# A change to a kernel

A Trainium2 kernel in raw Bass. Each change is traced through the code before it is run; then its result is given, and at the end why.

## The inputs

From the reference program:

~~~python
kernel_name = 'mk_recurrent_d2_jaxref_r4_f5de78'
~~~

The reference program's inputs, by name, type and shape:

~~~text
L0_attn_x: float32 [8, 512, 256]
L0_attn_w_qkv: float32 [768, 256]
L0_attn_w_swiglu: float32 [512, 256]
L0_attn_w_out: float32 [256, 256]
L0_ffn_router_w1: float32 [256, 128]
L0_ffn_router_w2: float32 [128, 16]
L0_ffn_w1: float32 [16, 256, 512]
L0_ffn_w2: float32 [16, 256, 512]
L0_ffn_w3: float32 [16, 512, 256]
L1_attn_ln_scale: float32 [256]
L1_attn_ln_bias: float32 [256]
L1_attn_wq: float32 [256, 256]
L1_attn_wk: float32 [256, 256]
L1_attn_wv: float32 [256, 256]
L1_ffn_Wr: float32 [256, 8]
L1_ffn_rb: float32 [8]
L1_ffn_W1: float32 [8, 256, 512]
L1_ffn_W2: float32 [8, 512, 256]
L1_ffn_W3: float32 [8, 256, 512]
L1_ffn_Ws1: float32 [256, 512]
L1_ffn_Ws2: float32 [512, 256]
L1_ffn_Ws3: float32 [256, 512]
~~~

## The kernel

This version passes the check below. Parts that the changes do not touch are left out, as marked.

~~~python
import numpy as np
import concourse.bass as bass
from concourse import mybir
from contextlib import ExitStack
F32 = mybir.dt.float32
F32R = mybir.dt.float32r
I32 = mybir.dt.int32
U32 = mybir.dt.uint32
ALU = mybir.AluOpType
ACT = mybir.ActivationFunctionType
AX = mybir.AxisListType
P = 128
NB, S, D = 8, 512, 256
NTOK = NB * S
T = S // P
DC = D // P
# ... lines 17 to 20 left out
E1, TOP = 8, 2
GS = 512
NG = (NTOK * TOP + E1 * (GS - 1)) // GS
NH, HD = 16, 16
# ... lines 25 to 27 left out
LN_EPS, LN1_EPS, RMS_EPS, CUM_EPS = 1e-5, 1e-6, 1.1920929e-07, 1e-6
def at(ap, i):
    names = "abcdef"[: len(ap.shape) - 1]
    inner = " ".join(names[1:])
    return ap[bass.ds(i, 1)].rearrange(f"o {names[0]} {inner} -> (o {names[0]}) {inner}")
def col(ap, i):
    names = "abcdef"[: len(ap.shape) - 2]
    inner = " ".join(names[1:])
    return ap[:, bass.ds(i, 1)].rearrange(f"p o {names[0]} {inner} -> p (o {names[0]}) {inner}")
def land(eng, k):
    eng.sem_inc(k.made, 1)
class Steps:
    def __init__(self, eng, sem, per_turn, turn):
        self.eng, self.sem, self.per_turn, self.base, self.n = eng, sem, per_turn, turn * per_turn, 0
    def step(self, ins):
        ins.then_inc(self.sem, 1)
        self.n += 1
    def wait(self, back=0):
        self.eng.wait_ge(self.sem, self.base + (self.n - back))
    def end(self):
        assert self.n == self.per_turn, (self.n, self.per_turn)
class Room:
    def __init__(self, nc, ctx, tag):
        self.nc, self.ctx, self.tag = nc, ctx, tag
    def sb(self, name, shape, dt=F32):
        return self.ctx.enter_context(self.nc.sbuf_tensor(self.tag + name, list(shape), dt))
    def banks(self, n):
        return [self.ctx.enter_context(self.nc.psum_tensor(f"{self.tag}bank{i}", [P, 512], F32)) for i in range(n)]
    def sem(self, name):
        return self.ctx.enter_context(self.nc.semaphore(self.tag + name))
# ... lines 58 to 62 left out
def normalise_stats(nc, own, k, x, stats, mean_var):
    land(nc.vector, k)
    for t in range(T):
        own.step(nc.vector.bn_stats(stats[:, t, :], x[:, t, :]))
    own.wait()
    land(nc.vector, k)
    for t in range(T):
        own.step(nc.vector.bn_aggr(mean_var[:, t, :], stats[:, t, :]))
def choose_tokens(nc, R, k):
    sb, sem = R.sb, R.sem
# ... lines 73 to 80 left out
    B = R.banks(3)
    row0_done, lgT, exp_done, listed, listedT, own_sem, nm = [sem(n) for n in ("row0_done", "lgT", "exp_done", "listed", "listedT", "dve", "nm")]
    with nc.Block() as block:
# ... lines 84 to 99 left out
        def _(dve):
# ... lines 101 to 112 left out
            src, dst = prob, prob2
            for r in range(CAP // 8):
# ... lines 115 to 120 left out
                src, dst = dst, src
# ... lines 122 to 132 left out
            for par in range(2):
                half = slice(par * CAP, (par + 1) * CAP)
                for dst, bank in ((k.slot_row, B[1]), (k.slot_share, B[2])):
                    src = bank[half, 0:P].rearrange("p (t i e) -> p i e t", i=2, e=E0)[:, par]
# ... lines 137 to 139 left out
def layer0_norm(nc, R, k, m, x_b, xn_b, f_b, w):
    sb, sem = R.sb, R.sem
    rw1, rw2 = sb("rw1", [P, DC, RH]), sb("rw2", [P, E0])
    x, xn = [sb(f"x{u}", [P, T, D]) for u in range(NB)], [sb(f"xn{u}", [P, T, D]) for u in range(2)]
    stats, mv = sb("stats", [P, T, 6]), sb("mv", [P, NB, T, 2])
    veps, rstd, small = sb("veps", [P, NB, T]), sb("rstd", [P, NB, T]), sb("small", [P, 3, NB * T])
    hT = sb("hT", [P, 2, S])
    B = R.banks(8)
    r_in, x_in, xn_out = sem("r_in"), [sem(f"x_in{u}") for u in range(2)], [sem(f"xn_out{u}") for u in range(2)]
    stats_done, veps_done, rstd_done, xn_done = [sem(n) for n in ("stats_done", "veps_done", "rstd_done", "xn_done")]
    xT_ps, xT_sb, h_ps, h_sb, lg_ps, lg_sb, r_done = [sem(n) for n in ("xT_ps", "xT_sb", "h_ps", "h_sb", "lg_ps", "lg_sb", "r_done")]
    with nc.Block() as block:
        @block.sync
        def _(sp):
            def load_x(n):
                sp.wait_ge(x_in[n % 2], 16 * (n // 2))
                sp.dma_start(x[n][:], at(x_b, n)).then_inc(x_in[n % 2], 16)
# ... lines 157 to 172 left out
        def _(pe):
# ... lines 174 to 189 left out
            def logits(n):
                pe.wait_ge(h_sb, n + 1)
                if n >= 2:
                    pe.wait_ge(lg_sb, n - 1)
                for t in range(T):
                    ins = nc.tensor.matmul(B[6 + n % 2][:, t * E0:(t + 1) * E0], hT[:, n % 2, t * P:(t + 1) * P], rw2[:], start=True, stop=True)
                ins.then_inc(lg_ps, 1)
# ... lines 197 to 241 left out
        def _(dve):
            def statistics(n):
                dve.wait_ge(x_in[n % 2], 16 * (n // 2 + 1))
                dve.wait_ge(stats_done, 2 * T * n)
                land(nc.vector, k)
                for t in range(T):
                    nc.vector.bn_stats(stats[:, t, :], x[n][:, t, :]).then_inc(stats_done, 1)
                dve.wait_ge(stats_done, 2 * T * n + T)
                land(nc.vector, k)
                for t in range(T):
                    nc.vector.bn_aggr(mv[:, n, t, :], stats[:, t, :]).then_inc(stats_done, 1)
                dve.wait_ge(stats_done, 2 * T * (n + 1))
                nc.vector.tensor_scalar(veps[:, n, :], mv[:, n, :, 1], LN_EPS, None, ALU.add).then_inc(veps_done, 1)
            def normalised(n):
                dve.wait_ge(rstd_done, n + 1)
                if n >= 2:
                    dve.wait_ge(xn_out[n % 2], 16 * (n // 2))
                    dve.wait_ge(xT_ps, n - 1)
                for t in range(T):
                    ins = nc.vector.tensor_scalar(xn[n % 2][:, t, :], x[n][:, t, :], mv[:, n, t, 0:1], rstd[:, n, t:t + 1], ALU.subtract, ALU.mult)
                ins.then_inc(xn_done, 1)
            def logits(n):
                dve.wait_ge(lg_ps, n + 1)
                nc.vector.tensor_copy(k.logits[:, :, n, :], B[6 + n % 2][:, 0:T * E0].rearrange("p (t e) -> p t e", e=E0)).then_inc(lg_sb, 1)
# ... lines 266 to 275 left out
def layer0_mix_and_experts(nc, R, k, m, xn_rows, xn_b, s0_b, f_rows, xs_g, none_rows, wsw_d, w1_d, w2_d, w3_d):
    sb, sem = R.sb, R.sem
    ST = NB * CAP // P
    small, ssq, scale = sb("small", [P, 4, 2 * T]), sb("ssq", [P, T, 2]), sb("scale", [P, T, 2])
# ... lines 280 to 284 left out
    sg, guT, s0 = sb("sg", [P, S]), sb("guT", [P, DC, S]), sb("s0", [P, T, D])
    raw = [sb(f"raw{i}", s) for i, s in enumerate(([P, DC, FF], [P, DC, FF], [P, FC, D]))]
    w1, w2 = [[[sb(f"{n}{u}{part}", [P, DC, FF], F32R) for part in ("hi", "lo")] for u in range(2)] for n in ("w1", "w2")]
    w3 = [sb("w3" + part, [P, FC, D], F32R) for part in ("hi", "lo")]
    xeT, heT = [[sb(n + part, s, F32R) for part in ("hi", "lo")] for n, s in (("xeT", [P, DC, S]), ("heT", [P, FC, S]))]
    h, sge, ye = sb("h", [P, 2, S]), sb("sge", [P, 2, S]), sb("ye", [P, ST, D])
    xg = [sb(f"xg{u}", [P, ST, D]) for u in range(2)]
    B = R.banks(8)
    GATE, VALUE, YE, QK, V, MIX = B[0], B[1], B[2:4], B[4], B[5], B[6:8]
    filled, xres_in, s0_out = sem("filled"), sem("xres_in"), sem("s0_out")
    qkv_ps, qkv_sb, ssq_done, scale_done, small_done = [sem(n) for n in ("qkv_ps", "qkv_sb", "ssq_done", "scale_done", "small_done")]
    exp_done, kv_done, sums_done, cum_ps = [sem(n) for n in ("exp_done", "kv_done", "sums_done", "cum_ps")]
    den_steps, y_done, yT_ps, yT_hi, yT_lo = [sem(n) for n in ("den_steps", "y_done", "yT_ps", "yT_hi", "yT_lo")]
    uv_ps, sg_done, gu_done, out_ps, s0_done = [sem(n) for n in ("uv_ps", "sg_done", "gu_done", "out_ps", "s0_done")]
# ... lines 299 to 302 left out
        sem(n) for n in ("xT_ps", "x_hi", "x_lo", "up_ps", "sge_done", "h_done", "h_hi", "h_lo", "ye_ps", "ye_done")]
# ... lines 304 to 316 left out
    with nc.Block() as block:
# ... lines 318 to 435 left out
        def _(act):
# ... lines 437 to 457 left out
            def gate(n, j):
                act.wait_ge(uv_ps, DC * n + j + 1)
                act.wait_ge(gu_done, DC * n + j)
                nc.scalar.activation(sg[:], MIX[0][:], ACT.Silu).then_inc(sg_done, 1)
# ... lines 462 to 478 left out
            def high_h(e, f):
# ... lines 480 to 482 left out
                nc.scalar.activation(heT[0][:, f, :], h[:, f % 2, :], ACT.Copy).then_inc(h_hi, 1)
# ... lines 484 to 491 left out
            nc.scalar.activation(wsw[0][:], raw[0][:], ACT.Copy).then_inc(yT_hi, 1)
# ... lines 493 to 517 left out
        def _(pool):
            def factors(n):
# ... lines 520 to 524 left out
                own.wait()
# ... lines 526 to 528 left out
                own.wait()
                land(pool, k)
                own.step(nc.gpsimd.tensor_scalar(s[2], s[1], RMS_EPS, None, ALU.add))
                own.wait()
                own.step(nc.gpsimd.tensor_tensor(s[3], s[2], m.half[:, 0:2 * T], ALU.pow))
                own.wait()
# ... lines 535 to 537 left out
                nc.gpsimd.tensor_tensor(scale[:, :, 1], z[:, :, 1], m.r2[:, n * T:(n + 1) * T], ALU.mult).then_inc(scale_done, 1)
                own.wait()
                own.end()
            def partial(n):
                pool.wait_ge(kv_done, T * (n + 1))
                pool.wait_ge(cum_ps, T * n)
                nc.gpsimd.tensor_tensor(sums[:, 0, :], wkv[:, 0, :], wkv[:, 1, :], ALU.add).then_inc(sums_done, 1)
                pool.wait_ge(sums_done, 2 * n + 1)
                nc.gpsimd.tensor_tensor(sums[:, 1, :], sums[:, 0, :], wkv[:, 2, :], ALU.add).then_inc(sums_done, 1)
            def fetch(e):
# ... lines 548 to 551 left out
                for t in range(ST):
                    nc.gpsimd.indirect_dma_start(xg[u][:, t, :], None, xn_rows, bass.IndirectOffsetOnAxis(k.slot_row[:, e, t:t + 1], 0)).then_inc(xg_in[u], 16)
            def combine(e):
# ... lines 555 to 557 left out
                for t in range(ST):
                    nc.gpsimd.indirect_dma_start(f_rows, bass.IndirectOffsetOnAxis(k.slot_row[:, e, t:t + 1], 0), ye[:, t, :], None,
                                                 compute_op=ALU.add).then_inc(f_out, 16)
# ... lines 561 to 576 left out
        def _(dve):
# ... lines 578 to 585 left out
            def keys_values(n):
                dve.wait_ge(cum_ps, T * n)
                dve.wait_ge(sums_done, 2 * n)
                for t in range(T):
                    dve.wait_ge(exp_done, 2 * T * n + t + 1)
                    nc.vector.scalar_tensor_tensor(wkv[:, t, D:], qkv[:, t, 2 * D:], m.r2[:, n * T + t:n * T + t + 1], wkv[:, t, 0:D],
                                                   ALU.mult, ALU.mult).then_inc(kv_done, 1)
            def divide(n, t):
                own = Steps(dve, den_steps, 3, T * n + t)
                bank, eq = MIX[t % 2], qkv[:, t, 0:D]
                dve.wait_ge(cum_ps, T * n + t + 1)
                dve.wait_ge(exp_done, 2 * T * n + T + t + 1)
                own.step(nc.vector.scalar_tensor_tensor(den[:, t % 2, :], bank[:, 0:D], CUM_EPS, eq, ALU.add, ALU.mult))
                own.wait()
                own.step(nc.vector.scalar_tensor_tensor(rec[:, t % 2, :], bank[:, 0:D], CUM_EPS, den[:, t % 2, :], ALU.add, ALU.add))
                own.wait()
                own.step(nc.vector.reciprocal(den[:, t % 2, :], rec[:, t % 2, :]))
                own.wait()
                own.end()
                if t == 0:
                    dve.wait_ge(yT_ps, n)
                nc.vector.tensor_tensor(y[:, t, :], bank[:, D:2 * D], den[:, t % 2, :], ALU.mult).then_inc(y_done, 1)
                dve.wait_ge(y_done, T * n + t + 1)
            def low_y(n):
                for ch in range(DC):
                    dve.wait_ge(yT_hi, 1 + DC * n + ch + 1)
                    nc.vector.tensor_tensor(yT[1][:, ch, :], MIX[ch][:], yT[0][:, ch, :].bitcast(F32), ALU.subtract).then_inc(yT_lo, 1)
            def gated(n, j):
                dve.wait_ge(sg_done, DC * n + j + 1)
                if j == 0:
                    dve.wait_ge(out_ps, n)
                nc.vector.tensor_tensor(guT[:, j, :], MIX[1][:], sg[:], ALU.mult).then_inc(gu_done, 1)
            def residual(n):
                dve.wait_ge(out_ps, n + 1)
                dve.wait_ge(xres_in, 16 * (n + 1))
                for i in range(2):
                    part = s0[:, 2 * i:2 * i + 2, :].rearrange("p t d -> p (t d)")
                    ins = nc.vector.tensor_tensor(part, MIX[i][:], part, ALU.add)
                ins.then_inc(s0_done, 1)
            def low_w(i, e):
                dst = (w1[e % 2], w2[e % 2], w3)[i]
                dve.wait_ge(w_hi, 3 * e + i + 1)
                nc.vector.tensor_tensor(dst[1][:], raw[i][:], dst[0][:].bitcast(F32), ALU.subtract).then_inc(w_lo, 1)
            def low_x(e):
                for c, bank in enumerate((GATE, VALUE)):
                    dve.wait_ge(x_hi, DC * e + c + 1)
                    ins = nc.vector.tensor_tensor(xeT[1][:, c, :], bank[:], xeT[0][:, c, :].bitcast(F32), ALU.subtract)
                ins.then_inc(x_lo, 1)
            def hidden(e, f):
                dve.wait_ge(sge_done, FC * e + f + 1)
                dve.wait_ge(h_lo, max(FC * e + f - 1, 0))
                nc.vector.tensor_tensor(h[:, f % 2, :], VALUE[:], sge[:, f % 2, :], ALU.mult).then_inc(h_done, 1)
            def low_h(e, f):
                dve.wait_ge(h_hi, FC * e + f + 1)
                nc.vector.tensor_tensor(heT[1][:, f, :], h[:, f % 2, :], heT[0][:, f, :].bitcast(F32), ALU.subtract).then_inc(h_lo, 1)
            dve.wait_ge(yT_hi, 1)
            nc.vector.tensor_tensor(wsw[1][:], raw[0][:], wsw[0][:].bitcast(F32), ALU.subtract).then_inc(yT_lo, 1)
            for i in range(3):
                low_w(i, 0)
            for kind, a, i in order:
                if kind == "qkv":
                    copy_qkv(a, i)
                    if a == 0 and i == T - 1:
                        low_x(0)
                elif kind == "sum":
                    divide(a, i)
                elif kind == "turn":
                    low_y(a)
                elif kind == "gates":
                    gated(a, i)
                elif kind == "out":
                    residual(a)
                elif kind == "up":
                    hidden(a, i)
                    if i == 1 and a:
                        low_w(2, a)
                    if i >= 2 and a + 1 < E0:
                        low_w(i - 2, a + 1)
                    low_h(a, i)
                elif kind == "down" and i == 0:
                    if a % 2 == 0:
                        keys_values(a // 2)
                    if a + 1 < E0:
                        low_x(a + 1)
def layer1_prepare(nc, R, k, x_b, s0_b, f0_b, x1_b, xn_b, v_b, qk_d, w):
# ... lines 671 to 876 stand in the diff
    row, scaled, biased = sb("row", [P, E1]), sb("scaled", [P, NT, E1]), sb("biased", [P, NT, E1])
    best, place = sb("best", [P, NT, 8]), sb("place", [P, NT, 8], U32)
    number, numberf = sb("number", [P, E1], I32), sb("numberf", [P, E1])
    group, groupf = sb("group", [P, NG], I32), sb("groupf", [P, NG])
    chosen = sb("chosen", [P, NT, TOP])
    hot = [sb(f"hot{i}", [P, NT, E1]) for i in range(TOP)]
    tmp, both, strict = sb("tmp", [P, NT, E1]), sb("both", [P, NT, E1]), sb("strict", [P, P])
    lg, ex, top, total = sb("lg", [P, TOP, NT]), sb("ex", [P, TOP, NT]), sb("top", [P, NT]), sb("total", [P, NT])
    run = [sb(f"run{i}", [P, NT, E1]) for i in range(2)]
    tile_total = sb("tile_total", [P, NT, E1])
    cnt, cnti, ng, ones8, upto, base = sb("cnt", [P, E1]), sb("cnti", [P, E1], I32), sb("ng", [P, E1]), sb("ones8", [P, E1]), sb("upto", [P, E1]), sb("base", [P, E1])
    past, owner, ownerf, slot = sb("past", [P, NG, E1]), sb("owner", [P, NG]), sb("ownerf", [P, NG]), sb("slot", [P, NT])
    B = R.banks(2)
    made, rb_in, exp_in, exp_done, counted, ranks, own_sem = [sem(n) for n in ("made", "rb_in", "exp_in", "exp_done", "counted", "ranks", "dve")]
    def over(ap, shape, axis):
        return ap.unsqueeze(axis).broadcast_to(shape)
    with nc.Block() as block:
        @block.sync
        def _(sp):
            sp.dma_start(row[:], rb_row).then_inc(rb_in, 16)
        @block.gpsimd
        def _(pool):
            nc.gpsimd.iota(number[:], pattern=[[1, E1]], base=0, channel_multiplier=0).then_inc(made, 1)
            nc.gpsimd.iota(group[:], pattern=[[1, NG]], base=0, channel_multiplier=0).then_inc(made, 1)
            nc.gpsimd.tensor_tensor(strict[:], k.upper[:], k.ident[:], ALU.subtract).then_inc(made, 1)
        @block.tensor
        def _(pe):
            pe.wait_ge(counted, 1)
            flat = both[:].rearrange("p n e -> p (n e)")
            nc.tensor.matmul(B[0][:, 0:NT * E1], strict[:], flat, start=True, stop=True)
            nc.tensor.matmul(B[1][:, 0:NT * E1], k.ones[:], flat, start=True, stop=True).then_inc(ranks, 1)
# ... lines 908 to 912 left out
        def _(dve):
            own = Steps(dve, own_sem, 0, 0)
            def do(ins):
                own.step(ins)
                own.wait()
# ... lines 918 to 923 left out
            do(v.tensor_scalar(scaled[:], k.logits1[:].rearrange("p b t e -> p (b t) e"), float(D) ** -0.5, None, ALU.mult))
            do(v.tensor_tensor(biased[:], scaled[:], over(row[:], [P, NT, E1], 1), ALU.add))
            for n in range(NT):
                own.step(v.max(best[:, n, :], biased[:, n, :]))
            for n in range(NT):
                own.wait(NT - 1)
                own.step(v.max_index(place[:, n, :], best[:, n, :], biased[:, n, :]))
            own.wait()
            do(v.tensor_copy(chosen[:], place[:, :, 0:TOP]))
            for i in range(TOP):
                own.step(v.tensor_tensor(hot[i][:], over(numberf[:], [P, NT, E1], 1), over(chosen[:, :, i], [P, NT, E1], 2), ALU.is_equal))
            own.wait()
            v.tensor_tensor(both[:], hot[0][:], hot[1][:], ALU.add).then_inc(counted, 1)
            for i in range(TOP):
                do(v.tensor_tensor(tmp[:], hot[i][:], scaled[:], ALU.mult))
                do(v.tensor_reduce(lg[:, i, :], tmp[:], AX.X, ALU.add))
            do(v.tensor_tensor(top[:], lg[:, 0, :], lg[:, 1, :], ALU.max))
            for i in range(TOP):
                ins = v.tensor_tensor(lg[:, i, :], lg[:, i, :], top[:], ALU.subtract)
            ins.then_inc(exp_in, 1)
            dve.wait_ge(exp_done, 1)
            do(v.tensor_tensor(total[:], ex[:, 0, :], ex[:, 1, :], ALU.add))
            do(v.reciprocal(top[:], total[:]))
            for i in range(TOP):
                own.step(v.scalar_tensor_tensor(k.weight[:, i, :], ex[:, i, :], 0.5, top[:], ALU.mult, ALU.mult))
            dve.wait_ge(ranks, 1)
            do(v.tensor_copy(tile_total[:].rearrange("p n e -> p (n e)"), B[1][:, 0:NT * E1]))
            src, step, turn = tile_total, 1, 0
            while step < NT:
# ... lines 953 to 955 left out
                src, step, turn = dst, 2 * step, turn + 1
# ... lines 957 to 974 left out
def layer1_attend_and_feed(nc, R, k, qk_v, v_v, xn_b, xs_rows, xs_g, f_rows, fs_b, own, shared):
    sb, sem = R.sb, R.sem
# ... lines 977 to 990 left out
    w3, w1, w2 = [[[sb(f"{n}{u}{part}", s, F32R) for part in ("hi", "lo")] for u in range(2)]
                  for n, s in (("w3", [P, DC, FF]), ("w1", [P, DC, FF]), ("w2", [P, FC, D]))]
    xT = [sb("xT" + part, [P, DC, GS], F32R) for part in ("hi", "lo")]
    hT = [[sb(f"hT{u}{part}", [P, FC, GS], F32R) for part in ("hi", "lo")] for u in range(2)]
# ... lines 995 to 998 left out
    q_in, v_in, m_in, k_set = [sem(f"q_in{i}") for i in range(NR)], sem("v_in"), sem("m_in"), sem("k_set")
    p1_ps, mx_done, mT_ps, mh_done, ml_done, s_ps, p_done, pv_ps, oT_sb, oT_ps, den_done, o_done, xa_done = [
        sem(n) for n in ("p1_ps", "mx_done", "mT_ps", "mh_done", "ml_done", "s_ps", "p_done", "pv_ps", "oT_sb", "oT_ps", "den_done", "o_done", "xa_done")]
    rows_out, marked, fs_out = sem("rows_out"), sem("marked"), sem("fs_out")
    w31_in, w2_in, xg_in, f_out, marks_set = [sem(n) for n in ("w31_in", "w2_in", "xg_in", "f_out", "marks_set")]
    xT_ps, x_hi, x_lo, w_hi, w31_lo, w2_lo, gate_ps, up_ps, tg_done, act_done, h_done, h_hi, h_lo, y_ps, y_done = [
        sem(n) for n in ("xT_ps", "x_hi", "x_lo", "w_hi", "w31_lo", "w2_lo", "gate_ps", "up_ps", "tg_done", "act_done", "h_done", "h_hi", "h_lo", "y_ps", "y_done")]
# ... lines 1006 to 1009 left out
    with nc.Block() as block:
        @block.sync
        def _(sp):
            def load_qk(g):
# ... lines 1014 to 1016 left out
                for s in range(2):
                    for r, l in enumerate((0, 0, 1)):
                        sp.dma_start(qa[g % NR][HALF * s + r * HD:HALF * s + (r + 1) * HD].bitcast(F32), qk_v[l][0][q][s][b]).then_inc(q_in[g % NR], 16)
                sp.wait_ge(k_set, 2 * min(g + 1, NR))
                for s in range(2):
                    for r, l in enumerate((0, 1, 0)):
                        sp.dma_start(ka[g % NR][HALF * s + r * HD:HALF * s + (r + 1) * HD].bitcast(F32), qk_v[l][1][q][s][b]).then_inc(q_in[g % NR], 16)
# ... lines 1024 to 1036 left out
            def load_w(i, v):
                if v:
                    owner = sp.value_load(k.owner[0:1, bass.ds(v - 1, 1)], min_val=0, max_val=E1 - 1)
                    sp.wait_ge(w31_lo if i < 2 else w2_lo, 2 * (v - 1) + i + 1 if i < 2 else v)
                    sp.dma_start(raw[i][:], at(own[i], owner)).then_inc((w31_in, w31_in, w2_in)[i], 16)
                else:
                    sp.dma_start(raw[i][:], shared[i]).then_inc((w31_in, w31_in, w2_in)[i], 16)
            def load_x(e):
                sp.wait_ge(xT_ps, e)
                sp.wait_ge(rows_out, min(e, NB) * TOP * T * 16)
                if e < NB:
                    sp.dma_start(xg[:, :, 0:D], at(xn_b, e)).then_inc(xg_in, 16)
                else:
                    sp.wait_ge(marks_set, e - NB)
                    sp.dma_start(xg[:], at(xs_g, e - NB)).then_inc(xg_in, 16)
            def store(e, i):
                if 0 <= e < NB:
                    sp.wait_ge(y_done, 2 * e + i + 1)
                    sp.dma_start(at(fs_b, e)[:, 2 * i:2 * i + 2, :], y[:, 2 * i:2 * i + 2, :]).then_inc(fs_out, 16)
# ... lines 1056 to 1276 left out
        def _(act):
# ... lines 1278 to 1306 left out
            def weighted(e, i):
# ... lines 1308 to 1314 left out
                for t in (2 * i, 2 * i + 1):
                    scale = weight[x % 4][:, t:t + 1] if x >= 0 else 0.5
# ... lines 1317 to 1451 left out
def finish(nc, R, k, fs_b, x1_b, out_b):
    sb, sem = R.sb, R.sem
    fs, x1 = [[sb(f"{n}{u}", [P, T, D]) for u in range(2)] for n in ("fs", "x1")]
    g, s2, y = [[sb(f"{n}{u}", [P, T, D]) for u in range(2)] for n in ("g", "s2", "y")]
    in_ = [sem("in0"), sem("in1")]
    g_done, s2_done, y_done = [sem(n) for n in ("g_done", "s2_done", "y_done")]
    y_out = [sem("y_out0"), sem("y_out1")]
    def flat(ap):
        return ap.rearrange("p t d -> p (t d)")
# ... lines 1461 to 1498 left out
    k.ident, k.ones, k.upper = R.sb("ident", [P, P]), R.sb("ones", [P, P]), R.sb("upper", [P, P])
    k.pad, k.token = R.sb("pad", [P, T, ROW]), R.sb("token", [P, NT], I32)
    k.logits = R.sb("logits", [P, T, NB, E0])
    k.slot_row, k.slot_share = R.sb("slot_row", [P, E0, NB * CAP // P], U32), R.sb("slot_share", [P, E0, NB * CAP // P])
    k.weight, k.slot1, k.owner = R.sb("weight", [P, TOP, NT]), R.sb("slot1", [P, NB, TOP, T], U32), R.sb("owner", [P, NG], I32)
    k.logits1 = R.sb("logits1", [P, NB, T, E1])
# ... lines 1505 to 1520 left out
def build(nc, a, out, phases=9):
# ... lines 1522 to 1528 left out
    xn0, s0, f0 = scratch("xn0", [NTOK, D]), scratch("s0", [NTOK, D]), scratch("f0", [NTOK, D])
    fs1, x1 = scratch("fs1", [NTOK + S, D]), scratch("x1", [NTOK, D])
# ... lines 1531 to 1534 left out
    with ExitStack() as whole:
        constants(nc, Room(nc, whole, "c_"), k)
        with ExitStack() as stage:
            m = Constants()
            R = Room(nc, stage, "m0_")
            m.wqkv, m.wout, m.xnT = R.sb("wqkv", [P, DC, 3 * D]), R.sb("wout", [P, DC, D]), R.sb("xnT", [P, DC, NTOK])
            m.r2, m.r2sq, m.r2neg, m.half = [R.sb(n, [P, NT]) for n in ("r2", "r2sq", "r2neg", "half")]
            m.w_in, m.zeroed = R.sem("w_in"), R.sem("zeroed")
# ... lines 1543 to 1551 left out
        k.xa_all = Room(nc, whole, "x_").sb("xa_all", [P, NB, T, D])
        if phases < 3:
            return
        lnw, lnb = a["ln_scale"], a["ln_bias"]
        weights = {n: chunked(a[n]) for n in ("wq", "wk", "wv", "Wr", "Ws1", "Ws3", "Ws2")}
        weights.update(lnw=lnw.rearrange("(c p) -> p c", p=P), lnb=lnb.rearrange("(c p) -> p c", p=P),
                       lnw_row=lnw.partition_broadcast(P), lnb_row=lnb.partition_broadcast(P))
# ... lines 1559 to 1594 left out
~~~

## The check

Each version is built for the chip and then run in the instruction-level simulator with its race detector on. The run must end, and the outputs must be finite and agree with the reference within bounds. A version can fail by a data race, a semaphore race, a deadlock, NaN or inf, wrong values, a read of memory that it has not written, or a refusal by the build. The simulator fills memory that was never written with NaN and refuses most reads of bytes that still belong to an earlier tile.

## Change 1, to the kernel above

~~~diff
--- before.py
+++ after.py
@@ -671,206 +671,279 @@
     sb, sem = R.sb, R.sem
     wq, wk, wv, wr = sb("wq", [P, DC, D]), sb("wk", [P, DC, D]), sb("wv", [P, DC, D]), sb("wr", [P, DC, E1])
     lnw, lnb, lnw_row, lnb_row = sb("lnw", [P, DC]), sb("lnb", [P, DC]), sb("lnw_row", [P, D]), sb("lnb_row", [P, D])
-    x, s0, f0, g = sb("x", [P, T, D]), sb("s0", [P, T, D]), sb("f0", [P, T, D]), sb("g", [P, T, D])
-    stats, mv, veps, rstd = sb("stats", [P, T, 6]), sb("mv", [P, T, 2]), sb("veps", [P, T]), sb("rstd", [P, T])
+    x, s0, f0, g, x1, xn, xa = [[sb(f"{n}{u}", [P, T, D]) for u in range(2)] for n in ("x", "s0", "f0", "g", "x1", "xn", "xa")]
+    xas = sb("xas", [P, T, D])
+    stats, mv, veps, rstd = sb("stats", [P, T, 6]), sb("mv", [P, 2, T, 2]), sb("veps", [P, T]), sb("rstd", [P, T])
     half, small, ra = sb("half", [P, T]), sb("small", [P, 3, T]), sb("ra", [P, T])
-    xn, xa, xas = sb("xn", [P, T, D]), sb("xa", [P, T, D]), sb("xas", [P, T, D])
-    xnT, xaT = sb("xnT", [P, DC, S]), sb("xaT", [P, DC, S])
-    hi, lo = sb("hi", [P, 2, S], F32R), sb("lo", [P, 2, S], F32R)
-    v = sb("v", [P, T, NH, 2 * HD])
+    xnT, xaT = [[sb(f"{n}{u}", [P, DC, S]) for u in range(2)] for n in ("xnT", "xaT")]
+    hi, lo = sb("hi", [P, 2 * DC, S], F32R), sb("lo", [P, 2 * DC, S], F32R)
+    v = [sb(f"v{u}", [P, T, NH, 2 * HD]) for u in range(2)]
     B = R.banks(8)
-    x1 = sb("x1", [P, T, D])
-    w_in, x_in, x1_out, xn_out, v_out = [sem(n) for n in ("w_in", "x_in", "x1_out", "xn_out", "v_out")]
-    part_out = [sem("part_out0"), sem("part_out1")]
-    (g_done, sg0_done, x1_done, veps_done, rstd_done, ra_done, xn_done, xa_done, xas_done, xall_done, tr_ps, tr_sb, lg_ps, lg_sb, v_set, v_ps, v_sb,
-     qk_ps, hi_done, lo_done, dve1, pool1) = [
-        sem(n) for n in ("g_done", "sg0_done", "x1_done", "veps_done", "rstd_done", "ra_done", "xn_done", "xa_done", "xas_done", "xall_done", "tr_ps", "tr_sb",
-                         "lg_ps", "lg_sb", "v_set", "v_ps", "v_sb", "qk_ps", "hi_done", "lo_done", "dve1", "pool1")]
-    def turns(eng, turn):
-        turn(0, None)
-        with eng.Fori(0, NB - 1) as b:
-            turn(b + 1, b)
-        turn(None, NB - 1)
+    NE = 2 * DC + 1
+    w_in = sem("w_in")
+    x_in, x1_out, xn_out, v_out, part_out = [[sem(f"{n}{u}") for u in range(2)] for n in ("x_in", "x1_out", "xn_out", "v_out", "part_out")]
+    (g_done, sg_done, x1_done, stats_done, veps_done, rstd_done, small_done, ra_done, xn_done, xa_done, xas_done, xall_done, tr_ps, tr_sb, ring_ps, hi_done, ring_free,
+     v_set, v_ps, v_sb) = [
+        sem(n) for n in ("g_done", "sg_done", "x1_done", "stats_done", "veps_done", "rstd_done", "small_done", "ra_done", "xn_done", "xa_done", "xas_done", "xall_done",
+                         "tr_ps", "tr_sb", "ring_ps", "hi_done", "ring_free", "v_set", "v_ps", "v_sb")]
     def flat(ap):
         return ap.rearrange("p t d -> p (t d)")
+    def entry(n, i):
+        return NE * n + i
     with nc.Block() as block:
         @block.sync
         def _(sp):
-            loads = [(wq, w["wq"]), (wk, w["wk"]), (wv, w["wv"]), (wr, w["Wr"]),
-                     (lnw, w["lnw"]), (lnb, w["lnb"]), (lnw_row, w["lnw_row"]), (lnb_row, w["lnb_row"])]
             def load_x(n):
-                for buf, src in ((x, x_b), (s0, s0_b), (f0, f0_b)):
-                    sp.dma_start(buf[:], at(src, n)).then_inc(x_in, 16)
-            LAST = NB - 1
+                u = n % 2
+                if n >= 2:
+                    sp.wait_ge(x1_done, n - 1)
+                for buf, src in ((f0, f0_b), (s0, s0_b), (x, x_b)):
+                    sp.dma_start(buf[u][:], at(src, n)).then_inc(x_in[u], 16)
+            def store_rows(n):
+                sp.wait_ge(x1_done, n + 1)
+                sp.dma_start(at(x1_b, n), x1[n % 2][:]).then_inc(x1_out[n % 2], 16)
+                sp.wait_ge(xn_done, n + 1)
+                sp.dma_start(at(xn_b, n), xn[n % 2][:]).then_inc(xn_out[n % 2], 16)
+            def store_parts(n):
+                for i in range(2 * DC):
+                    sp.wait_ge(hi_done, 2 * DC * n + i + 1)
+                    sp.dma_start(at(qk_d[i], n), hi[:, i, :].bitcast(F32)).then_inc(part_out[i % 2], 16)
+                    sp.wait_ge(ring_free, entry(n, i) + 1)
+                    sp.dma_start(at(qk_d[2 * DC + i], n), lo[:, i, :].bitcast(F32)).then_inc(part_out[i % 2], 16)
+                sp.wait_ge(v_sb, 2 * (n + 1))
+                sp.dma_start(at(v_b, n), v[n % 2][:].rearrange("p t h d -> p t (h d)")).then_inc(v_out[n % 2], 16)
             load_x(0)
+            load_x(1)
             with nc.allow_non_contiguous_dma(reason="two columns of layer norm weights"):
-                for buf, src in loads:
-                    sp.dma_start(buf[:], src).then_inc(w_in, 16)
-            def turn(n, c):
-                if c is not None:
-                    for i in range(2 * DC):
-                        u = i % 2
-                        sp.wait_ge(hi_done, 2 * DC * c + i + 1)
-                        sp.dma_start(at(qk_d[i], c), hi[:, u, :].bitcast(F32)).then_inc(part_out[u], 16)
-                        sp.wait_ge(lo_done, 2 * DC * c + i + 1)
-                        sp.dma_start(at(qk_d[2 * DC + i], c), lo[:, u, :].bitcast(F32)).then_inc(part_out[u], 16)
-                    sp.wait_ge(v_sb, T * (c + 1))
-                    sp.dma_start(at(v_b, c), v[:].rearrange("p t h d -> p t (h d)")).then_inc(v_out, 16)
-                if n is not None:
-                    sp.wait_ge(x1_done, n + 1)
-                    sp.dma_start(at(x1_b, n), x1[:]).then_inc(x1_out, 16)
-                    sp.wait_ge(xn_done, n + 1)
-                    sp.dma_start(at(xn_b, n), xn[:]).then_inc(xn_out, 16)
-                    if not (isinstance(n, int) and n == LAST):
-                        load_x(n + 1)
-            turn(0, None)
-            with sp.Fori(0, NB - 2) as b:
-                turn(b + 1, b)
-            turn(LAST, LAST - 1)
-            turn(None, NB - 1)
-            sp.wait_ge(x1_out, 16 * NB)
-            sp.wait_ge(xn_out, 16 * NB)
-            sp.wait_ge(v_out, 16 * NB)
+                for buf, name in ((wq, "wq"), (wk, "wk"), (wv, "wv"), (wr, "Wr"), (lnw, "lnw"), (lnb, "lnb"), (lnw_row, "lnw_row"), (lnb_row, "lnb_row")):
+                    sp.dma_start(buf[:], w[name]).then_inc(w_in, 16)
+            store_rows(0)
+            load_x(2)
+            for n in range(NB):
+                if n + 1 < NB:
+                    store_rows(n + 1)
+                if n + 3 < NB:
+                    load_x(n + 3)
+                store_parts(n)
             for u in range(2):
-                sp.wait_ge(part_out[u], 4 * 16 * NB)
+                sp.wait_ge(x1_out[u], 16 * NB // 2)
+                sp.wait_ge(xn_out[u], 16 * NB // 2)
+                sp.wait_ge(v_out[u], 16 * NB // 2)
+                sp.wait_ge(part_out[u], 2 * DC * 16 * NB)
         @block.tensor
         def _(pe):
-            def transposed(src, waits, count):
-                pe.wait_ge(*waits)
-                pe.wait_ge(tr_sb, count)
+            def transposed(n, i):
+                pe.wait_ge((xn_done, xa_done)[i], n + 1)
+                if n:
+                    pe.wait_ge(tr_sb, 2 * (n - 1) + i + 1)
                 for ch in range(DC):
                     for t in range(T):
-                        ins = nc.tensor.transpose(B[ch][:, t * P:(t + 1) * P], src[:, t, ch * P:(ch + 1) * P], k.ident[:])
+                        ins = nc.tensor.transpose(B[2 * i + ch][:, t * P:(t + 1) * P], (xn, xa)[i][n % 2][:, t, ch * P:(ch + 1) * P], k.ident[:])
                 ins.then_inc(tr_ps, 1)
-            def turn(n, c):
-                if c is not None:
-                    pe.wait_ge(w_in, 8 * 16)
-                    pe.wait_ge(tr_sb, 2 * (c + 1))
-                    pe.wait_ge(v_sb, T * c)
-                    for t in range(T):
-                        for ch in range(DC):
-                            ins = nc.tensor.matmul(B[6][:, t * E1:(t + 1) * E1], xnT[:, ch, t * P:(t + 1) * P], wr[:, ch, :],
-                                                   start=ch == 0, stop=ch == DC - 1)
-                    ins.then_inc(lg_ps, 1)
-                    pe.wait_ge(lo_done, 2 * DC * c)
-                    for i in range(2 * DC):
-                        for ch in range(DC):
-                            ins = nc.tensor.matmul(B[2 + i][:], (wq, wk)[i // DC][:, ch, (i % DC) * P:(i % DC + 1) * P], xaT[:, ch, :],
-                                                   start=ch == 0, stop=ch == DC - 1)
-                        ins.then_inc(qk_ps, 1)
-                    for t in range(T):
-                        if t == 1:
-                            pe.wait_ge(lg_sb, c + 1)
-                        if t >= 2:
-                            pe.wait_ge(v_sb, T * c + t - 1)
-                        for ch in range(DC):
-                            ins = nc.tensor.matmul(B[7 - t % 2][:, 0:D], xaT[:, ch, t * P:(t + 1) * P], wv[:, ch, :],
-                                                   start=ch == 0, stop=ch == DC - 1)
-                        ins.then_inc(v_ps, 1)
-                if n is not None:
-                    transposed(xn, (xn_done, n + 1), 2 * n)
-                    transposed(xa, (xa_done, n + 1), 2 * n + 1)
-            turns(pe, turn)
+            def ring(n, i):
+                if entry(n, i) >= 2:
+                    pe.wait_ge(ring_free, entry(n, i) - 1)
+                return B[4 + entry(n, i) % 2]
+            def project(n, i):
+                bank = ring(n, i)
+                for ch in range(DC):
+                    ins = nc.tensor.matmul(bank[:], (wq, wk)[i // DC][:, ch, (i % DC) * P:(i % DC + 1) * P], xaT[n % 2][:, ch, :],
+                                           start=ch == 0, stop=ch == DC - 1)
+                ins.then_inc(ring_ps, 1)
+            def logits(n):
+                bank = ring(n, 2 * DC)
+                for t in range(T):
+                    for ch in range(DC):
+                        ins = nc.tensor.matmul(bank[:, t * E1:(t + 1) * E1], xnT[n % 2][:, ch, t * P:(t + 1) * P], wr[:, ch, :],
+                                               start=ch == 0, stop=ch == DC - 1)
+                ins.then_inc(ring_ps, 1)
+            def values(n, i):
+                if n:
+                    pe.wait_ge(v_sb, 2 * (n - 1) + i + 1)
+                for t in (2 * i, 2 * i + 1):
+                    for ch in range(DC):
+                        ins = nc.tensor.matmul(B[6 + i][:, (t % 2) * D:(t % 2 + 1) * D], xaT[n % 2][:, ch, t * P:(t + 1) * P], wv[:, ch, :],
+                                               start=ch == 0, stop=ch == DC - 1)
+                ins.then_inc(v_ps, 1)
+            transposed(0, 0)
+            transposed(0, 1)
+            pe.wait_ge(w_in, 8 * 16)
+            for n in range(NB):
+                if n + 1 < NB:
+                    transposed(n + 1, 0)
+                    transposed(n + 1, 1)
+                pe.wait_ge(tr_sb, 2 * (n + 1))
+                for i in range(2 * DC):
+                    project(n, i)
+                logits(n)
+                for i in range(2):
+                    values(n, i)
         @block.scalar
         def _(act):
-            def turn(n, c):
-                if c is not None:
-                    for i in range(2 * DC):
-                        act.wait_ge(qk_ps, 2 * DC * c + i + 1)
-                        act.wait_ge(part_out[i % 2], 2 * 16 * (DC * c + i // 2))
-                        nc.scalar.activation(hi[:, i % 2, :], B[2 + i][:], ACT.Copy).then_inc(hi_done, 1)
-                if n is not None:
-                    act.wait_ge(x_in, 3 * 16 * (n + 1))
-                    act.wait_ge(sg0_done, n)
-                    nc.scalar.activation(g[:], f0[:], ACT.Silu).then_inc(g_done, 1)
-                if n is not None:
-                    act.wait_ge(tr_ps, 2 * n + 1)
-                    if c is not None:
-                        act.wait_ge(v_ps, T * (c + 1))
-                    for ch in range(DC):
-                        ins = nc.scalar.activation(xnT[:, ch, :], B[ch][:], ACT.Copy)
-                    ins.then_inc(tr_sb, 1)
-                    act.wait_ge(w_in, 8 * 16)
-                    act.wait_ge(tr_ps, 2 * n + 2)
-                    for ch in range(DC):
-                        ins = nc.scalar.activation(xaT[:, ch, :], B[ch][:], ACT.Identity, scale=lnw[:, ch:ch + 1], bias=lnb[:, ch:ch + 1])
-                    ins.then_inc(tr_sb, 1)
-            turns(act, turn)
+            def gate(n):
+                act.wait_ge(x_in[n % 2], 3 * 16 * (n // 2 + 1))
+                if n >= 2:
+                    act.wait_ge(x1_done, n - 1)
+                nc.scalar.activation(g[n % 2][:], f0[n % 2][:], ACT.Silu).then_inc(g_done, 1)
+            def turned(n):
+                act.wait_ge(tr_ps, 2 * n + 1)
+                for ch in range(DC):
+                    if n >= 2:
+                        act.wait_ge(ring_ps, entry(n - 1, 0))
+                    ins = nc.scalar.activation(xnT[n % 2][:, ch, :], B[ch][:], ACT.Copy)
+                ins.then_inc(tr_sb, 1)
+                act.wait_ge(tr_ps, 2 * n + 2)
+                if n >= 2:
+                    act.wait_ge(v_ps, 2 * (n - 1))
+                for ch in range(DC):
+                    ins = nc.scalar.activation(xaT[n % 2][:, ch, :], B[2 + ch][:], ACT.Identity, scale=lnw[:, ch:ch + 1], bias=lnb[:, ch:ch + 1])
+                ins.then_inc(tr_sb, 1)
+            def high(n, i):
+                act.wait_ge(ring_ps, entry(n, i) + 1)
+                if n:
+                    act.wait_ge(part_out[i % 2], 2 * DC * 16 * n)
+                nc.scalar.activation(hi[:, i, :], B[4 + entry(n, i) % 2][:], ACT.Copy).then_inc(hi_done, 1)
+            gate(0)
+            gate(1)
+            act.wait_ge(w_in, 8 * 16)
+            turned(0)
+            for n in range(NB):
+                if n + 1 < NB:
+                    turned(n + 1)
+                if n + 2 < NB:
+                    gate(n + 2)
+                for i in range(2 * DC):
+                    high(n, i)
         @block.gpsimd
         def _(pool):
-            nc.gpsimd.memset(v[:, :, :, HD:2 * HD], 0.0).then_inc(v_set, 1)
-            nc.gpsimd.memset(half[:], -0.5).then_inc(v_set, 1)
-            pool.wait_ge(v_set, 2)
-            nc.gpsimd.memset(v[:, :, :, HD:HD + 1], 1.0).then_inc(v_set, 1)
-            def turn(n, c):
-                if n is None:
-                    return
-                own = Steps(pool, pool1, 3, n)
+            def deviation(n):
                 pool.wait_ge(veps_done, n + 1)
-                pool.wait_ge(xn_done, n)
+                if n:
+                    pool.wait_ge(xn_done, n)
                 nc.gpsimd.tensor_tensor(rstd[:], veps[:], half[:], ALU.pow).then_inc(rstd_done, 1)
                 pool.wait_ge(rstd_done, n + 1)
-                own.step(nc.gpsimd.tensor_tensor(small[:, 0, :], rstd[:], rstd[:], ALU.mult))
-                own.wait()
-                own.step(nc.gpsimd.tensor_tensor(small[:, 1, :], small[:, 0, :], mv[:, :, 1], ALU.mult))
-                own.wait()
+                nc.gpsimd.tensor_tensor(small[:, 0, :], rstd[:], rstd[:], ALU.mult).then_inc(small_done, 1)
+                pool.wait_ge(small_done, 3 * n + 1)
+                nc.gpsimd.tensor_tensor(small[:, 1, :], small[:, 0, :], mv[:, n % 2, :, 1], ALU.mult).then_inc(small_done, 1)
+                pool.wait_ge(small_done, 3 * n + 2)
                 land(pool, k)
-                own.step(nc.gpsimd.tensor_scalar(small[:, 2, :], small[:, 1, :], LN1_EPS, None, ALU.add))
-                own.wait()
-                own.end()
-                pool.wait_ge(xa_done, n)
+                nc.gpsimd.tensor_scalar(small[:, 2, :], small[:, 1, :], LN1_EPS, None, ALU.add).then_inc(small_done, 1)
+                pool.wait_ge(small_done, 3 * n + 3)
+                if n:
+                    pool.wait_ge(xa_done, n)
                 nc.gpsimd.tensor_tensor(ra[:], small[:, 2, :], half[:], ALU.pow).then_inc(ra_done, 1)
-                pool.wait_ge(w_in, 8 * 16)
+            def keep(n):
                 pool.wait_ge(xa_done, n + 1)
+                if n:
+                    pool.wait_ge(xall_done, n)
                 for t in range(T):
-                    ins = nc.gpsimd.tensor_tensor(xas[:, t, :], xa[:, t, :], lnw_row[:], ALU.mult)
+                    ins = nc.gpsimd.tensor_tensor(xas[:, t, :], xa[n % 2][:, t, :], lnw_row[:], ALU.mult)
                 ins.then_inc(xas_done, 1)
                 pool.wait_ge(xas_done, n + 1)
                 for t in range(T):
-                    ins = nc.gpsimd.tensor_tensor(col(k.xa_all, n)[:, t, :], xas[:, t, :], lnb_row[:], ALU.add)
+                    ins = nc.gpsimd.tensor_tensor(k.xa_all[:, n, t, :], xas[:, t, :], lnb_row[:], ALU.add)
                 ins.then_inc(xall_done, 1)
-            turns(pool, turn)
+            nc.gpsimd.memset(half[:], -0.5).then_inc(v_set, 1)
+            for u in range(2):
+                nc.gpsimd.memset(v[u][:, :, :, HD:2 * HD], 0.0).then_inc(v_set, 1)
+            pool.wait_ge(v_set, 3)
+            for u in range(2):
+                nc.gpsimd.memset(v[u][:, :, :, HD:HD + 1], 1.0).then_inc(v_set, 1)
+            deviation(0)
+            pool.wait_ge(w_in, 8 * 16)
+            for n in range(NB):
+                keep(n)
+                if n + 1 < NB:
+                    deviation(n + 1)
+            pool.wait_ge(xall_done, NB)
         @block.vector
         def _(dve):
-            def turn(n, c):
-                if c is not None:
-                    dve.wait_ge(lg_ps, c + 1)
-                    nc.vector.tensor_copy(k.logits1[:, bass.ds(c, 1)].rearrange("p o t e -> p (o t e)"), B[6][:, 0:T * E1]).then_inc(lg_sb, 1)
-                    for i in range(2 * DC):
-                        dve.wait_ge(hi_done, 2 * DC * c + i + 1)
-                        nc.vector.tensor_tensor(lo[:, i % 2, :], B[2 + i][:], hi[:, i % 2, :].bitcast(F32), ALU.subtract).then_inc(lo_done, 1)
-                    dve.wait_ge(v_out, 16 * c)
-                    for t in range(T):
-                        dve.wait_ge(v_ps, T * c + t + 1)
-                        nc.vector.tensor_copy(v[:, t, :, 0:HD], B[7 - t % 2][:, 0:D].rearrange("p (h d) -> p h d", d=HD)).then_inc(v_sb, 1)
-                if n is not None:
-                    own = Steps(dve, dve1, 2 * T, n)
-                    dve.wait_ge(g_done, n + 1)
-                    nc.vector.tensor_tensor(flat(g[:]), flat(g[:]), flat(s0[:]), ALU.mult).then_inc(sg0_done, 1)
-                    dve.wait_ge(sg0_done, n + 1)
-                    dve.wait_ge(x1_out, 16 * n)
-                    nc.vector.tensor_tensor(flat(x1[:]), flat(g[:]), flat(x[:]), ALU.add).then_inc(x1_done, 1)
-                    dve.wait_ge(x1_done, n + 1)
-                    dve.wait_ge(ra_done, n)
-                    normalise_stats(nc, own, k, x1, stats, mv)
-                    own.wait()
-                    own.end()
-                    nc.vector.tensor_scalar(veps[:], mv[:, :, 1], LN_EPS, None, ALU.add).then_inc(veps_done, 1)
-                if n is not None:
-                    dve.wait_ge(rstd_done, n + 1)
-                    dve.wait_ge(xn_out, 16 * n)
-                    dve.wait_ge(tr_ps, 2 * n)
-                    for t in range(T):
-                        ins = nc.vector.tensor_scalar(xn[:, t, :], x1[:, t, :], mv[:, t, 0:1], rstd[:, t:t + 1], ALU.subtract, ALU.mult)
-                    ins.then_inc(xn_done, 1)
-                    dve.wait_ge(xn_done, n + 1)
-                    dve.wait_ge(ra_done, n + 1)
-                    dve.wait_ge(xas_done, n)
-                    for t in range(T):
-                        ins = nc.vector.tensor_scalar(xa[:, t, :], xn[:, t, :], ra[:, t:t + 1], None, ALU.mult)
-                    ins.then_inc(xa_done, 1)
-            dve.wait_ge(v_set, 3)
-            turns(dve, turn)
+            def residual(n):
+                u = n % 2
+                dve.wait_ge(g_done, n + 1)
+                dve.wait_ge(x_in[u], 3 * 16 * (n // 2 + 1))
+                nc.vector.tensor_tensor(flat(g[u][:]), flat(g[u][:]), flat(s0[u][:]), ALU.mult).then_inc(sg_done, 1)
+                dve.wait_ge(sg_done, n + 1)
+                if n >= 2:
+                    dve.wait_ge(x1_out[u], 16 * (n // 2))
+                    dve.wait_ge(xn_done, n - 1)
+                nc.vector.tensor_tensor(flat(x1[u][:]), flat(g[u][:]), flat(x[u][:]), ALU.add).then_inc(x1_done, 1)
+            def statistics(n):
+                dve.wait_ge(x1_done, n + 1)
+                if n:
+                    dve.wait_ge(stats_done, 2 * T * n)
+                    dve.wait_ge(rstd_done, n)
+                land(nc.vector, k)
+                for t in range(T):
+                    nc.vector.bn_stats(stats[:, t, :], x1[n % 2][:, t, :]).then_inc(stats_done, 1)
+                dve.wait_ge(stats_done, 2 * T * n + T)
+                if n >= 2:
+                    dve.wait_ge(xn_done, n - 1)
+                    dve.wait_ge(small_done, 3 * (n - 1))
+                land(nc.vector, k)
+                for t in range(T):
+                    nc.vector.bn_aggr(mv[:, n % 2, t, :], stats[:, t, :]).then_inc(stats_done, 1)
+                dve.wait_ge(stats_done, 2 * T * (n + 1))
+                nc.vector.tensor_scalar(veps[:], mv[:, n % 2, :, 1], LN_EPS, None, ALU.add).then_inc(veps_done, 1)
+            def normalised(n):
+                u = n % 2
+                dve.wait_ge(rstd_done, n + 1)
+                if n >= 2:
+                    dve.wait_ge(xn_out[u], 16 * (n // 2))
+                    dve.wait_ge(tr_ps, 2 * (n - 2) + 1)
+                    dve.wait_ge(xa_done, n - 1)
+                for t in range(T):
+                    ins = nc.vector.tensor_scalar(xn[u][:, t, :], x1[u][:, t, :], mv[:, u, t, 0:1], rstd[:, t:t + 1], ALU.subtract, ALU.mult)
+                ins.then_inc(xn_done, 1)
+            def again(n):
+                u = n % 2
+                dve.wait_ge(xn_done, n + 1)
+                dve.wait_ge(ra_done, n + 1)
+                if n >= 2:
+                    dve.wait_ge(tr_ps, 2 * (n - 2) + 2)
+                    dve.wait_ge(xas_done, n - 1)
+                for t in range(T):
+                    ins = nc.vector.tensor_scalar(xa[u][:, t, :], xn[u][:, t, :], ra[:, t:t + 1], None, ALU.mult)
+                ins.then_inc(xa_done, 1)
+            def low(n, i):
+                dve.wait_ge(hi_done, 2 * DC * n + i + 1)
+                if n:
+                    dve.wait_ge(part_out[i % 2], 2 * DC * 16 * n)
+                nc.vector.tensor_tensor(lo[:, i, :], B[4 + entry(n, i) % 2][:], hi[:, i, :].bitcast(F32), ALU.subtract).then_inc(ring_free, 1)
+            def logits(n):
+                dve.wait_ge(ring_ps, entry(n, 2 * DC) + 1)
+                nc.vector.tensor_copy(k.logits1[:, n].rearrange("p t e -> p (t e)"), B[4 + entry(n, 2 * DC) % 2][:, 0:T * E1]).then_inc(ring_free, 1)
+            def values(n, i):
+                dve.wait_ge(v_ps, 2 * n + i + 1)
+                if n >= 2:
+                    dve.wait_ge(v_out[n % 2], 16 * (n // 2))
+                nc.vector.tensor_copy(v[n % 2][:, 2 * i:2 * i + 2, :, 0:HD], B[6 + i][:].rearrange("p (t h d) -> p t h d", t=2, d=HD)).then_inc(v_sb, 1)
+            def front(n):
+                residual(n)
+                statistics(n)
+            front(0)
+            normalised(0)
+            again(0)
+            dve.wait_ge(v_set, 5)
+            for n in range(-1, NB):
+                if n + 2 < NB:
+                    front(n + 2)
+                if n >= 0:
+                    low(n, 0)
+                if n + 2 < NB:
+                    normalised(n + 2)
+                if n >= 0:
+                    low(n, 1)
+                if n + 2 < NB:
+                    again(n + 2)
+                if n >= 0:
+                    low(n, 2)
+                    low(n, 3)
+                    logits(n)
+                    for i in range(2):
+                        values(n, i)
+            dve.wait_ge(v_sb, 2 * NB)
+            dve.wait_ge(ring_free, NE * NB)
 def layer1_route(nc, R, k, rb_row):
     sb, sem = R.sb, R.sem
     assert TOP == 2
~~~

### Trace

1. The diff is one hunk that rewrites `layer1_prepare`.
- Buffers: `x, s0, f0, g, x1, xn, xa, xnT, xaT, v` are doubled (index `n % 2`), `mv` gains a parity axis, `hi, lo` grow to 4 slots. `NE = 5`, `entry(n, i) = 5n + i`.
- Semaphores: `x_in, x1_out, xn_out, v_out, part_out` come in pairs; `ring_ps, ring_free, stats_done, small_done, sg_done` are new.
- sync: unrolled; loads run ahead by up to three batches.
- tensor: transposes into B[0..3], projections and logits in a ring B[4], B[5], values in B[6], B[7].
- scalar: `gate, turned, high`, reordered.
- gpsimd: `deviation, keep`; five memsets on `v_set`.
- vector: nine helpers and a loop `for n in range(-1, NB)` with `front(n + 2)`, `normalised(n + 2)`, `again(n + 2)`.

2. Space. One `[P, T, D]` fp32 buffer is 4·256·4 = 4096 bytes a partition. Fourteen of them plus `xas`: 60 KiB. `xnT, xaT`: 4 × 4 KiB = 16 KiB. `hi, lo`: 2 × 8 KiB = 16 KiB. `v`: 2 × 4·16·32·4 = 16 KiB. Weights and rows about 8 KiB. `xa_all` 32 KiB. About 150 KiB plus constants whose sizes are partly left out, well below about 208 KiB. PSUM stays at eight banks; `values` writes 2·256 = 512 columns of B[6 + i], exactly one bank.

3. Issue orders, with NB = 8, DC = 2.
- PE: T(0,0), T(0,1), then n=0: T(1,0), T(1,1), project(0,0..3), logits(0), values(0); n=1: T(2,0), T(2,1), project(1,·) and so on.
- ACT: gate(0), gate(1), turned(0), then n=0: turned(1), gate(2), high(0,0..3); n=1: turned(2), gate(3), high(1,·).
- DVE: front(0), normalised(0), again(0); n=-1: front(1), normalised(1), again(1); n=0: front(2), low(0,0), normalised(2), low(0,1), again(2), low(0,2), low(0,3), logits(0), values(0); n=1: front(3), low(1,0), and so on.
- Pool: deviation(0), keep(0), deviation(1), keep(1), deviation(2), ...
- SP: load 0, load 1, weights, rows(0), load 2; n=0: rows(1), load 3, parts(0); n=1: rows(2), load 4, parts(1).

4. Does trip n=0 advance? `front(2)` needs `g_done >= 3`, from gate(2), which stands behind turned(1), which needs `tr_ps >= 4`, given after again(1). Met. low(0,0) needs `hi_done >= 1`; high(0,0) follows gate(2) and needs project(0,0), which needs `tr_sb >= 2`. Met. normalised(2) needs `rstd_done >= 3`, from deviation(2) after keep(1) (`xa_done >= 2`) and `veps_done >= 3`. Met. The ring advances: project(0,2) waits `ring_free >= 1`, given by low(0,0); project(0,3) waits 2, from low(0,1); logits waits 3, from low(0,2). Trip 0 completes.

5. Does trip n=1 advance? DVE begins with `front(3)`: `dve.wait_ge(g_done, 4)`. gate(3) on ACT stands behind turned(2), which waits `tr_ps >= 5`. T(2,0) on PE follows values(0) and needs `xn_done >= 3`, `tr_sb >= 3`, all given in trip 0. turned(2) also waits `ring_ps >= entry(1, 0) = 5` (logits(0) done) and `v_ps >= 2`. Met. gate(3) needs `x_in[1] >= 96`: load_x(3) is issued after rows(1) with `x1_done >= 2`. Met. high(1,0) waits `part_out[0] >= 64`: parts(0) issues i = 0 and 2, two DMAs each, 4·16 = 64, dependent only on trip 0. The suspected cycle does not form. For the general trip n: front(n+2) needs gate(n+2), after turned(n+1), after again(n+1) of the previous trip; load(n+2) sits on SP after rows(n) and before parts(n−1); rows(n+2) stands after parts(n) is not required by anything before trip n+2... it is issued in SP trip n+1, before parts(n+1), and needs `xn_done >= n + 3`, given in DVE trip n. No cycle. Final counts: `part_out` 64·8 = 512, `v_out` 16·4 = 64, `ring_free` 40, `v_sb` 16, all equal to the waits.

6. Can a DMA semaphore wait be met by different increments? `x_in[0]`: load 2 is issued after `x1_done >= 1`, which follows both waits for 48 (ACT's through `g_done`). `x1_out[0]`: wait for 16 in residual(2); rows(2) needs `x1_done >= 3`, later. `part_out[u] >= 64n`: parts(n) starts after `hi_done >= 4n + 1`, so after ACT's wait on `part_out[0]` in high(n,0). DVE's low(n,0) waits `hi_done >= 4n + 1` and then `part_out[0] >= 64n`, while SP may already issue the hi DMA of batch n on `part_out[0]`. The value had reached 64n, with all of batch n−1 landed, before that DMA, as ACT's wait shows, and DVE is ordered after it through `hi_done`. So the wait is already met. For `part_out[1]`, the first DMA of batch n follows `hi_done >= 4n + 2`, after ACT's wait in high(n,1): the same argument closes it.

7. Loads over live buffers. load_x(n) waits `x1_done >= n - 1`. `x[u]` is read by that add; `s0[u]` by the multiply before `sg_done`; `f0[u]` by gate before `g_done`. All are chained. gate(n) overwrites `g[u]` after the same count.

8. Single buffers. `rstd`: deviation(n) waits `xn_done >= n`; its own read at `small[:, 0]` lies behind its `small_done` waits. `veps`: statistics(n) waits `rstd_done >= n`. `ra`: written after `xa_done >= n`. `small[:, 2]` is read by the `ra` power of n−1 and rewritten in deviation(n); keep(n−1) waited `xa_done >= n`, which follows `ra_done >= n`. `xas`: read before `xall_done`, waited in keep. `mv[:, u]`: `small_done >= 3(n − 1)` and `xn_done >= n − 1`. `x1[u]`: bn_stats reads precede `xn_done` through `rstd_done`. `stats`: `stats_done >= 8n`.

9. PSUM. B[0], B[1]: T(n,0) waits `tr_sb >= 2n − 1`, the `xnT` copies of n−1; B[2], B[3] wait 2n. The increment rides on the last copy; the Trainium skill ("PSUM — Partial Sum Buffer") states that the ScalarE queue is strict FIFO. Ring: entry e waits `ring_free >= e − 1`, one DVE increment per entry in entry order; the ACT read precedes low through `hi_done`, so the two readers never share a bank at once. B[6 + i]: `v_sb >= 2(n − 1) + i + 1`. The two groups in one bank run one after the other; the second `start` clears bits, not data, and the first group is complete.

10. SBUF operands of PE. `xnT[u]` is rewritten after `ring_ps >= 5(n − 1)`, which is logits(n−2). `xaT[u]` after `v_ps >= 2(n − 1)`. `xn[u]`, `xa[u]`: `tr_ps`, `xn_out`, `xa_done`, `xas_done` waits cover every reader. `hi[:, i]` is read by low(n−1, i), ahead of the lo DMA counted in `part_out`. `v[u]`: memsets behind `v_set >= 5`, reuse behind `v_out[u]`. `half` is read after `v_set >= 3`, which the three first memsets alone can give.

11. Forecast. No cycle, no unordered access and no count mismatch is found; values are computed as before, with `logits1[:, n]` and `xa_all[:, n]` indexed by the same batch. The riskiest place is DVE's wait on `part_out[i % 2]` beside the next batch's DMA, closed by `act.wait_ge(part_out[i % 2], 2 * DC * 16 * n)` ahead of `hi_done`. The version is expected to pass.

Verdict before the run: it passes the check (chance of passing: 77 in 100).

### Result

The version passed the check. It also gave the right result on a Trainium2 chip.

## Why change 1 passed

A near version deadlocked:

~~~text
DeadlockException: Deadlock detected!
simulate(): machine quiescent with 41 timeline(s) still parked — deadlock:
  Core 0: PE waits for DVE, DVE waits for ACT, ACT waits for PE.
  Core 0: PE is stuck at I-6438 (Matmult, kernel.py:749): p1_ring_free (Sem193) 
~~~

From that version to this one:

~~~diff
--- before.py
+++ after.py
@@ -719,9 +719,10 @@
                     sp.dma_start(buf[:], w[name]).then_inc(w_in, 16)
             store_rows(0)
+            load_x(2)
             for n in range(NB):
-                if n + 2 < NB:
-                    load_x(n + 2)
                 if n + 1 < NB:
                     store_rows(n + 1)
+                if n + 3 < NB:
+                    load_x(n + 3)
                 store_parts(n)
             for u in range(2):
@@ -810,8 +811,8 @@
                 if n + 1 < NB:
                     turned(n + 1)
+                if n + 2 < NB:
+                    gate(n + 2)
                 for i in range(2 * DC):
                     high(n, i)
-                if n + 2 < NB:
-                    gate(n + 2)
         @block.gpsimd
         def _(pool):
@@ -927,19 +928,16 @@
             for n in range(-1, NB):
                 if n + 2 < NB:
-                    if n >= 0:
-                        low(n, 0)
                     front(n + 2)
-                    if n >= 0:
-                        low(n, 1)
+                if n >= 0:
+                    low(n, 0)
+                if n + 2 < NB:
                     normalised(n + 2)
-                    if n >= 0:
-                        low(n, 2)
+                if n >= 0:
+                    low(n, 1)
+                if n + 2 < NB:
                     again(n + 2)
-                    if n >= 0:
-                        low(n, 3)
-                else:
-                    for i in range(2 * DC):
-                        low(n, i)
                 if n >= 0:
+                    low(n, 2)
+                    low(n, 3)
                     logits(n)
                     for i in range(2):
~~~

The tightest place is trip n=0, where PE, DVE and ACT wait on each other around the two-bank ring. The rule comes from the code: each engine passes its waits in program order, so an increment must not stand behind a wait that depends on it.

`front(2)` on DVE waits `g_done >= 3`, which only `gate(2)` gives. Here `gate(n + 2)` stands before `high(n, i)`. It needs `x_in[0] >= 96` and `x1_done >= 1`, neither of which comes from PE's ring. So `front(2)` ends, `low(0, 0)` and `low(0, 1)` follow, and `ring_free` advances.

In the near version `gate(n + 2)` follows all four `high(n, i)`, and DVE runs `low(0, 0)`, `front(2)`, `low(0, 1)`. `low(0, 0)` brings `ring_free` to 1, which releases `project(0, 2)`. `project(0, 3)` waits `ring_free >= 2`, from `low(0, 1)`, which is behind `front(2)`. `front(2)` waits for `gate(2)`, which is behind `high(0, 3)` and its wait `ring_ps >= 4`, given by `project(0, 3)`. That matches the message: "PE waits for DVE, DVE waits for ACT, ACT waits for PE", with I-6438 stuck on `p1_ring_free`. Counted from the second diff, line 749 is the matmul in `project`, and by the waits above the call is `project(0, 3)`.

By the code, moving the gate alone opens this cycle, and the new DVE order without it would stall earlier, at `ring_free >= 1` (both not run).

The trace in hindsight. Step 4 decided it: it placed `gate(2)` ahead of `high(0, ·)` and followed `ring_free` through 1, 2, 3.

Step 5 has a garbled clause on `rows(n+2)`, ending "needs `xn_done >= n + 3`, given in DVE trip n". That count is right. The clause omits why the order is safe: `load_x(n + 4)` and `store_parts(n + 1)` stand behind it and are first needed in DVE trip n+2. Its counts 64, 96, 512, 64, 40 and 16 hold.

Step 1 miscounts the vector helpers: there are eight, not nine (`residual`, `statistics`, `normalised`, `again`, `low`, `logits`, `values`, `front`). Step 2 rested on constants whose sizes are left out; the build settles the space. The race detector accepted step 6's argument on `part_out` and step 8's indirect order on `small[:, 2]`.

To carry over. When a stage is unrolled into a software pipeline with a small PSUM ring, write out each engine's issue order for the first full trip. For every wait, check that the instruction giving the count does not stand behind a wait that needs a ring slot the waiter has yet to free.
